# A change to a kernel

A Trainium2 kernel in raw Bass. Each change is traced through the code before it is run; then its result is given, and at the end why.

## The inputs

From the reference program:

~~~python
kernel_name = 'mk_prb_d1_jaxref_r8_14e9fd'
_drawn_inputs = setup_inputs
def setup_inputs(seed: int=0):
    np.random.seed(seed)
    _w = jnp.asarray
    def _L0_attn_setup():
        import jax, jax.numpy as jnp
        import numpy as np
        B, T = (4, 256)
        D_MODEL = 128
        N_HEADS = 8
        HEAD_DIM = 32
        KV_LRANK = 64
        def _orthogonalize_per_head(w):
            chunks = w.reshape(N_HEADS, HEAD_DIM, D_MODEL)
            def ns(m):
                A = m @ m.T
                Bm = 1.5 * jnp.eye(HEAD_DIM, dtype=m.dtype) - 0.5 * A
                return Bm @ m
            return jax.vmap(ns)(chunks).reshape(w.shape)
        key = jax.random.key(seed)
        ks = jax.random.split(key, 6)
        def lin(k, out_dim, in_dim):
            bound = 1.0 / np.sqrt(in_dim)
            return jax.random.uniform(k, (out_dim, in_dim), jnp.float32, -bound, bound)
        Wq = _orthogonalize_per_head(lin(ks[0], N_HEADS * HEAD_DIM, D_MODEL))
        return {'x': jax.random.normal(ks[1], (B, T, D_MODEL), jnp.float32), 'Wq': Wq, 'Wkv_down': lin(ks[2], KV_LRANK, D_MODEL), 'Wk_up': lin(ks[3], N_HEADS * HEAD_DIM, KV_LRANK), 'Wv_up': lin(ks[4], N_HEADS * HEAD_DIM, KV_LRANK), 'Wo': lin(ks[5], D_MODEL, N_HEADS * HEAD_DIM)}
    _L0_attn_in = _L0_attn_setup()
    def _L0_ffn_setup():
        import jax, jax.numpy as jnp
        import numpy as np
        TOP_K = 2
        key = jax.random.key(seed)
        ks = jax.random.split(key, 5)
        B, T, D, F, E = (2, 256, 128, 512, 8)
        x = jax.random.normal(ks[0], (B, T, D), dtype=jnp.float32)
        router_w = jax.random.normal(ks[1], (D, E + 1), dtype=jnp.float32) * 0.02
        router_b = jax.random.normal(ks[2], (E + 1,), dtype=jnp.float32) * 0.02
        w1 = jax.random.normal(ks[3], (E, D, F), dtype=jnp.float32) * 0.02
        w2 = jax.random.normal(ks[4], (E, F, D), dtype=jnp.float32) * 0.02
        return {'x': x, 'router_w': router_w, 'router_b': router_b, 'w1': w1, 'w2': w2}
    _L0_ffn_in = _L0_ffn_setup()
    _d = {'L0_attn_x': _L0_attn_in['x'], 'L0_attn_Wq': _L0_attn_in['Wq'], 'L0_attn_Wkv_down': _L0_attn_in['Wkv_down'], 'L0_attn_Wk_up': _L0_attn_in['Wk_up'], 'L0_attn_Wv_up': _L0_attn_in['Wv_up'], 'L0_attn_Wo': _L0_attn_in['Wo'], 'L0_ffn_router_w': _L0_ffn_in['router_w'], 'L0_ffn_router_b': _L0_ffn_in['router_b'], 'L0_ffn_w1': _L0_ffn_in['w1'], 'L0_ffn_w2': _L0_ffn_in['w2']}
    _x0 = _d['L0_attn_x']
    _d['L0_attn_x'] = jax.random.normal(jax.random.fold_in(jax.random.key(seed), 1), (4, 1024, 128), dtype=_x0.dtype)
    del _x0
    return _d
def setup_inputs(seed=0):
    import zlib
    import numpy as np
    out = dict(_drawn_inputs(seed))
    spreads = {}
    factors = {'L0_attn_Wq': 7.567,
     'L0_attn_Wkv_down': 7.632,
     'L0_attn_Wk_up': 7.562,
     'L0_attn_Wv_up': 6.046,
     'L0_attn_Wo': 6.062,
     'L0_ffn_router_b': 36.296,
     'L0_ffn_w1': 45.68,
     'L0_ffn_w2': 41.517,
     'L0_ffn_router_w': 8.0}
    for name, (base, spread) in spreads.items():
        noise = np.random.default_rng([zlib.crc32(name.encode()), seed]).standard_normal(out[name].shape)
        drawn = base * np.exp(spread * noise) if base else spread * noise
        out[name] = jnp.asarray(drawn.astype(out[name].dtype))
    for name, factor in factors.items():
        out[name] = (out[name] * factor).astype(out[name].dtype)
    return out
~~~

## The kernel

This version passes the check below.

~~~python
import concourse.bass as bass
from concourse import mybir
from contextlib import ExitStack
B, T, D = 4, 1024, 128
H, HD, R = 8, 32, 64
E, F = 8, 512
N = B * T
W = 512
CH = N // W
TILES = N // 128
G = 4
KC = T // 128
FC = F // 128
E1 = E + 1
EPS = 1e-5
SCALE = HD ** -0.5
fp32 = mybir.dt.float32
f32r = mybir.dt.float32r
ALU = mybir.AluOpType
ACT = mybir.ActivationFunctionType
AX = mybir.AxisListType
AB = 3
MAXES = [("max", u) for u in range(G * 4 * 2)] + [("turn", 0)]
def projections(latent):
    lat = [("latent", j) for j in range(2)] if latent else []
    return lat + [(k, j) for j in range(2) for k in ("q", "k")] + [("v", j) for j in range(2)]
def cut(units, sizes):
    out, at = [], 0
    for s in sizes:
        out.append(units[at:at + s])
        at += s
    assert at == len(units)
    return out
def group_steps(g, last):
    nxt = [] if last and g == 1 else projections(latent=(g == 1))
    one = cut(MAXES, [5, 0, 5, 6, 6, 5, 6, 0])
    one[1], one[2] = nxt[:-2], nxt[-2:] + one[2]
    two = [[] for _ in range(8)] if last and g == 1 else cut(MAXES, [4, 4, 5, 5, 5, 5, 5, 0])
    for steps in (one, two):
        steps[7] = [("out", 0)]
    return one + two
PROLOGUE = projections(latent=True) + MAXES
BESIDE_EXPERTS = cut(list(enumerate(PROLOGUE)), [2, 2, 2, 2, 0, 0, 0, 4, 4, 4, 4, 4, 4, 4, 4, 1])
AUX_BATCH = sum(len(s) for g in range(2) for s in group_steps(g, False))
assert AUX_BATCH % AB == 0
def numbered(first, last):
    at = len(PROLOGUE) - (not first)
    for g in range(2):
        for s, units in enumerate(group_steps(g, last)):
            k, out = 2 * g + s // 8, []
            for kind, j in units:
                if not (first and k == 0 and kind == "out"):
                    out.append((kind, j, at))
                    at += 1
            yield g, k, s % 8, out
LAST_OUT = max(no for _, _, _, us in numbered(False, True) for _, _, no in us) + 1
def places(units, n=6):
    return [units[len(units) * j // n:len(units) * (j + 1) // n] for j in range(n)]
def find(first, last, kind, j, k):
    return next(no for _, kk, _, us in numbered(first, last) for t, jj, no in us if (t, jj, kk) == (kind, j, k))
def build(nc, xn_d, xT_d, wqT_d, wdT_d, wkT_d, wvT_d, woT_d, rw_d, rb_d, w1_d, w2_d, out_d):
    gates_d = nc.dram_tensor("gates_d", (E1, TILES, 4, 32), fp32, kind="Internal").ap()
    ctx = ExitStack()
    with ctx:
        def sb(name, shape, dt=fp32, at=ctx):
            return at.enter_context(nc.sbuf_tensor(name, shape, dt))
        def sem(name):
            return ctx.enter_context(nc.semaphore(name))
        ident = sb("ident", [128, 128])
        ones = sb("ones", [128, HD])
        xhi = sb("xhi", [D, N], f32r)
        xlo = sb("xlo", [D, N], f32r)
        acc = sb("acc", [D, N])
        wq_f = sb("wq_f", [D, H * HD])
        wq_hi = sb("wq_hi", [D, H * HD], f32r)
        wq_lo = sb("wq_lo", [D, H * HD], f32r)
        wd_f = sb("wd_f", [D, R])
        wd_hi = sb("wd_hi", [D, R], f32r)
        wd_lo = sb("wd_lo", [D, R], f32r)
        wk = sb("wk", [R, H * HD])
        wv = sb("wv", [R, H * HD])
        wo = sb("wo", [128, 2, D])
        def stacks(i):
            return (sb(f"qst{i}", [3 * HD + 1, 2, G, W], f32r), sb(f"kst{i}", [3 * HD + 1, G, T], f32r))
        early = stacks(0)
        lat = sb("lat", [R, T])
        v = [sb(f"v{i}", [128, KC, 128]) for i in range(2)]
        halfmax = sb("halfmax", [128, 2, G * 4, 2])
        qmax = sb("qmax", [128, 2, G * 4])
        maxT = sb("maxT", [G * 4, 2, 128], f32r)
        with ExitStack() as part:
            gid = sb("gid", [128, N], at=part)
        q_hi = sb("q_hi", [128, T], f32r)
        q_lo = sb("q_lo", [128, T], f32r)
        k_hi = sb("k_hi", [128, T], f32r)
        k_lo = sb("k_lo", [128, T], f32r)
        with ExitStack() as part:
            mv = sb("mv", [128, TILES, 2], at=part)
            rstd = sb("rstd", [128, TILES], at=part)
            rw = sb("rw", [D, E1], at=part)
            rb = sb("rb", [128, 4, E1], at=part)
            prob = sb("prob", [128, TILES, E1], at=part)
            key = sb("key", [128, TILES, E1], at=part)
            pick = sb("pick", [128, TILES, E1], at=part)
            left = sb("left", [128, TILES, E1], at=part)
            rank = sb("rank", [128, TILES, E1], at=part)
            top = sb("top", [128, TILES], at=part)
            gates = sb("gates", [128, E1, TILES], at=part)
            gatesT = sb("gatesT", [128, E1, 32], at=part)
            gbc = sb("gbc", [128, 2, N // 2], at=part)
            w1_f = sb("w1_f", [D, F], at=part)
            w2_f = sb("w2_f", [128, FC, D], at=part)
            w1_hi = sb("w1_hi", [D, 2, F], f32r, at=part)
            w1_lo = sb("w1_lo", [D, 2, F], f32r, at=part)
            w2_hi = sb("w2_hi", [128, 2, FC, D], f32r, at=part)
            w2_lo = sb("w2_lo", [128, 2, FC, D], f32r, at=part)
            hf = sb("hf", [128, 2, W], at=part)
            yg = sb("yg", [D, 2, W], at=part)
            same = sb("same", [D, W], at=part)
            with ExitStack() as norm_part:
                x = sb("x", [128, TILES, D], at=norm_part)
                stats = sb("stats", [128, TILES, 6], at=norm_part)
                xTf = sb("xTf", [D, 2, W], at=norm_part)
            h_hi = sb("h_hi", [128, 2, FC, W], f32r, at=part)
            h_lo = sb("h_lo", [128, 2, FC, W], f32r, at=part)
        late = stacks(1)
        qst, kst = (early[0], late[0]), (early[1], late[1])
        P = [sb(f"P{i}", [128, G, W]) for i in range(4)]
        Psum = [sb(f"Psum{i}", [128, G, W]) for i in range(2)]
        oT = sb("oT", [128, W])
        denT = sb("denT", [128, W])
        rsmall = sb("rsmall", [128, W // 32])
        rden = sb("rden", [128, W])
        on = sb("on", [128, W])
        st = [ctx.enter_context(nc.psum_tensor(f"st{i}", [128, W], fp32)) for i in range(3)]
        aux = [ctx.enter_context(nc.psum_tensor(f"aux{i}", [128, W], fp32)) for i in range(AB)]
        ps_o = ctx.enter_context(nc.psum_tensor("ps_o", [128, W], fp32))
        ps_d = ctx.enter_context(nc.psum_tensor("ps_d", [128, W], fp32))
        up_ps = st + [ps_d]
        x_in = [sem(f"x_in{i}") for i in range(4)]
        res_in = sem("res_in")
        const_in = sem("const_in")
        zeroed = sem("zeroed")
        ident_set = sem("ident_set")
        chain = sem("chain")
        var_set = sem("var_set")
        std_set = sem("std_set")
        xn_set = sem("xn_set")
        recip_set = sem("recip_set")
        x_turned = sem("x_turned")
        xT_copied = sem("xT_copied")
        xlo_set = sem("xlo_set")
        logits_set = sem("logits_set")
        logits_read = sem("logits_read")
        w_hi_set = sem("w_hi_set")
        shifted = sem("shifted")
        exped = sem("exped")
        gates_set = sem("gates_set")
        gatesT_set = sem("gatesT_set")
        gates_out = sem("gates_out")
        gid_in = sem("gid_in")
        w_in = sem("w_in")
        gbc_in = [sem(f"gbc_in{i}") for i in range(2)]
        w_split = sem("w_split")
        up_done = sem("up_done")
        gelu_done = sem("gelu_done")
        hlo_done = sem("hlo_done")
        down_done = sem("down_done")
        yg_done = sem("yg_done")
        yg_added = sem("yg_added")
        same_a = sem("same_a")
        stack_ones = sem("stack_ones")
        ones_in = sem("ones_in")
        aux_ready = sem("aux_ready")
        aux_free = [sem(f"aux_free{i}") for i in range(AB)]
        hi_done = sem("hi_done")
        qmax_done = sem("qmax_done")
        stacked = [sem(f"stacked{i}") for i in range(2)]
        max_in = [sem(f"max_in{i}") for i in range(2)]
        st_ready = sem("st_ready")
        exp_done = sem("exp_done")
        pv_done = sem("pv_done")
        psum_done = sem("psum_done")
        den_done = sem("den_done")
        den_read = sem("den_read")
        rec_done = sem("rec_done")
        rden_set = sem("rden_set")
        o_copied = sem("o_copied")
        on_done = sem("on_done")
        out_done = sem("out_done")
        PAIRS = E // 2
        ITEMS = 2 * CH
        STACK = 16 * 6 * G
        CONSTS = 16 * 10
        def split3(out, w_hi, w_lo, m_hi, m_lo, start, stop):
            nc.tensor.matmul(out, w_hi, m_lo, start=start, stop=False)
            nc.tensor.matmul(out, w_lo, m_hi, start=False, stop=False)
            return nc.tensor.matmul(out, w_hi, m_hi, start=False, stop=stop)
        def sections(eng, batch):
            batch(0, True, False)
            with eng.Fori(1, B - 1) as b:
                batch(b, False, False)
            batch(B - 1, False, True)
        SUMS = KC - 2
        def absorbed(c):
            return (1, 1, 2, 3, 4, 4, 5, 6)[c]
        ST = G * KC
        def units_read(b, no):
            return AUX_BATCH // AB * b + no // AB + 1
        def wait_unit_read(eng, b, no):
            eng.wait_ge(aux_free[no % AB], units_read(b, no))
        block = ctx.enter_context(nc.Block())
        @block.sync
        def _(sp):
            xv = xn_d.rearrange("(t p) d -> p t d", p=128)
            for i in range(4):
                sp.dma_start(x[:, 8 * i:8 * i + 8, :], xv[:, 8 * i:8 * i + 8, :]).then_inc(x_in[i], 16)
            sp.dma_start(rw[:, :], rw_d).then_inc(const_in, 16)
            for t in range(4):
                sp.dma_start(rb[:, t, :], rb_d.partition_broadcast(128)).then_inc(const_in, 16)
            sp.dma_start(wq_f[:, :], wqT_d).then_inc(const_in, 16)
            sp.dma_start(wd_f[:, :], wdT_d).then_inc(const_in, 16)
            sp.dma_start(wk[:, :], wkT_d).then_inc(const_in, 16)
            sp.dma_start(wv[:, :], wvT_d).then_inc(const_in, 16)
            sp.dma_start(wo[:, :, :], woT_d.rearrange("(g p) d -> p g d", p=128)).then_inc(const_in, 16)
            sp.dma_start(w1_f[:, :], w1_d[0]).then_inc(w_in, 16)
            sp.dma_start(w2_f[:, :, :], w2_d[0].rearrange("(c p) d -> p c d", p=128)).then_inc(w_in, 16)
            sp.dma_start(acc[:, :], xT_d).then_inc(res_in, 16)
            sp.wait_ge(gatesT_set, 1)
            for a in range(4):
                sp.dma_start(gates_d[:, :, a, :].rearrange("e t p -> t e p"),
                             gatesT[32 * a:32 * a + 32, :, :]).then_inc(gates_out, 16)
            sp.wait_ge(gates_out, 64)
            rows = gates_d.rearrange("e t a p -> e (t a p)")
            def load_gates(e, half):
                src = rows[bass.ds(e, 1), N // 2 * half:N // 2 * (half + 1)].rearrange("e n -> (e n)")
                sp.dma_start(gbc[:, half, :], src.partition_broadcast(128)).then_inc(gbc_in[half], 16)
            load_gates(0, 0)
            sp.dma_start(gid[:, :], rows[E].partition_broadcast(128)).then_inc(gid_in, 16)
            load_gates(0, 1)
            def load_weights(e):
                sp.wait_ge(w_split, e)
                sp.dma_start(w1_f[:, :], w1_d[bass.ds(e, 1)].rearrange("e d f -> d (e f)")).then_inc(w_in, 16)
                sp.dma_start(w2_f[:, :, :],
                             w2_d[bass.ds(e, 1)].rearrange("e (c p) d -> p (e c) d", p=128)).then_inc(w_in, 16)
            def pair(p, last):
                for j in range(2):
                    e = 2 * p + j
                    if last and j == 1:
                        max_row(0, len(PROLOGUE) - 1, 0)
                        break
                    load_weights(e + 1)
                    for half in range(2):
                        sp.wait_ge(yg_done, 1 + CH * e + CH // 2 * (half + 1))
                        load_gates(e + 1, half)
                        if last and half == 0:
                            stack(0, PROLOGUE.index(("k", 1)), 0)
            def held(value):
                return value if isinstance(value, int) else sp.snap(value)
            def stack(b, no, par):
                wait_unit_read(sp, b, no)
                for h in range(G):
                    rows = slice(HD * h, HD * (h + 1))
                    for r, src in enumerate((k_hi, k_lo, k_hi)):
                        sp.dma_start(kst[par][HD * r:HD * (r + 1), h, :].bitcast(fp32),
                                     src[rows, :].bitcast(fp32)).then_inc(stacked[par], 16)
                    for r, src in enumerate((q_hi, q_hi, q_lo)):
                        sp.dma_start(qst[par][HD * r:HD * (r + 1), :, h, :].bitcast(fp32),
                                     src[rows, :].rearrange("p (a w) -> p a w", a=2)
                                     .bitcast(fp32)).then_inc(stacked[par], 16)
            def max_row(b, no, k):
                wait_unit_read(sp, b, no)
                par, half = (k % 4) // 2, k % 2
                sp.dma_start(qst[par][3 * HD:3 * HD + 1, half, :, :].rearrange("p h w -> p (h w)").bitcast(fp32),
                             maxT[:, k % 2, :].bitcast(fp32)).then_inc(max_in[k % 2], 16)
            def store(b, no, half):
                at = T * b + W * half if half == 0 or no == LAST_OUT else T * b - W
                at, count = held(at), held(units_read(b, no))
                sp.wait_ge(aux_free[no % AB], count)
                sp.dma_start(out_d[:, bass.ds(at, W)], acc[:, bass.ds(at, W)]).then_inc(out_done, 16)
            with sp.Fori(0, PAIRS - 1) as p:
                pair(p, False)
            pair(PAIRS - 1, True)
            sp.wait_ge(yg_added, 2 + CH * E)
            sp.dma_start(kst[1][3 * HD:3 * HD + 1, :, :].rearrange("p h t -> p (h t)").bitcast(fp32),
                         kst[0][3 * HD:3 * HD + 1, :, :].rearrange("p h t -> p (h t)").bitcast(fp32)
                         ).then_inc(ones_in, 16)
            def batch(b, first, last):
                def no(kind, j, k):
                    return find(first, last, kind, j, k)
                stack(b, no("k", 1, 0), 1)
                max_row(b, no("turn", 0, 0), 1)
                if not first:
                    store(b, no("out", 0, 0), 1)
                max_row(b, no("turn", 0, 1), 2)
                if not last:
                    stack(b, no("k", 1, 2), 0)
                max_row(b, no("turn", 0, 2), 3)
                if not last:
                    max_row(b, no("turn", 0, 3), 4)
                store(b, no("out", 0, 3), 0)
            sections(sp, batch)
            store(B - 1, LAST_OUT, 1)
            sp.wait_ge(out_done, 16 * CH)
        @block.gpsimd
        def _(pool):
            nc.gpsimd.memset(ident[:, :], 0.0).then_inc(zeroed, 1)
            nc.gpsimd.memset(ones[:, :], 1.0).then_inc(zeroed, 1)
            nc.gpsimd.iota(rank[:, :, :], pattern=[[0, TILES], [-1, E1]], base=2 * E1, channel_multiplier=0,
                           allow_small_or_imprecise_dtypes=True).then_inc(zeroed, 1)
            pool.wait_ge(zeroed, 3)
            nc.gpsimd.affine_select(out=ident[:, :], in_=ident[:, :], compare_op=ALU.not_equal, fill=1.0, base=0,
                                    pattern=[[-1, 128]], channel_multiplier=1).then_inc(ident_set, 1)
            pool.wait_ge(ident_set, 1)
            nc.gpsimd.memset(kst[0][3 * HD:3 * HD + 1, :, :].bitcast(fp32), 1.0).then_inc(stack_ones, 1)
            pool.sem_inc(yg_added, 2)
            pool.wait_ge(stack_ones, 1)
            pool.wait_ge(res_in, 16)
            def add_gated(m, k):
                pool.wait_ge(yg_done, 2 + m)
                pool.wait_ge(yg_added, 2 + m)
                cols = slice(W * (k % CH), W * (k % CH + 1))
                nc.gpsimd.tensor_tensor(acc[:, cols], acc[:, cols], yg[:, k % 2, :], ALU.add).then_inc(yg_added, 1)
            for k in range(ITEMS):
                add_gated(k, k)
                if k < CH:
                    cols = slice(W * k, W * (k + 1))
                    if k == 0:
                        pool.wait_ge(xlo_set, CH)
                        pool.wait_ge(gid_in, 16)
                    else:
                        pool.wait_ge(same_a, 3 * k)
                    nc.gpsimd.tensor_tensor(same[:, :], xhi[:, cols].bitcast(fp32), xlo[:, cols].bitcast(fp32),
                                            ALU.add).then_inc(same_a, 1)
                    pool.wait_ge(same_a, 3 * k + 1)
                    nc.gpsimd.tensor_tensor(same[:, :], same[:, :], gid[:, cols], ALU.mult).then_inc(same_a, 1)
                    pool.wait_ge(same_a, 3 * k + 2)
                    pool.wait_ge(yg_added, 3 + k)
                    nc.gpsimd.tensor_tensor(acc[:, cols], acc[:, cols], same[:, :], ALU.add).then_inc(same_a, 1)
                elif k == CH:
                    pool.wait_ge(same_a, 3 * CH)
            with pool.Fori(1, PAIRS) as p:
                for k in range(ITEMS):
                    add_gated(ITEMS * p + k, k)
            def accumulate(i, c, first):
                pool.wait_ge(exp_done, ST * i + G * (c + 1))
                total = Psum[c // 4]
                if c % 4 == 1:
                    if not first:
                        pool.wait_ge(den_done, 2 * i - 1 + c // 4)
                    other = P[(c - 1) % 4]
                else:
                    pool.wait_ge(psum_done, SUMS * i + absorbed(c) - 1)
                    other = total
                nc.gpsimd.tensor_tensor(total[:, :, :], other[:, :, :], P[c % 4][:, :, :], ALU.add).then_inc(psum_done, 1)
            def batch(b, first, last):
                for k in range(4):
                    for c in (1, 2, 3, 5, 6, 7):
                        accumulate(4 * b + k, c, first and k == 0)
            sections(pool, batch)
        @block.scalar
        def _(act):
            act.sem_inc(gelu_done, 4)
            def deviations(r):
                act.wait_ge(var_set, r + 1)
                tiles = slice(8 * r, 8 * r + 8)
                nc.scalar.activation(rstd[:, tiles], rstd[:, tiles], ACT.Sqrt).then_inc(std_set, 1)
            deviations(0)
            for c in range(CH):
                if c % 2 == 0 and c // 2 + 1 < 4:
                    deviations(c // 2 + 1)
                cols = slice(W * c, W * (c + 1))
                act.wait_ge(x_turned, c + 1)
                nc.scalar.copy(xhi[:, cols], aux[c % 2][:, :])
                if c >= 2:
                    act.wait_ge(logits_set, c - 1)
                nc.scalar.copy(xTf[:, c % 2, :], aux[c % 2][:, :]).then_inc(xT_copied, 1)
            act.wait_ge(shifted, 1)
            nc.scalar.activation(prob[:, :, :], prob[:, :, :], ACT.Exp).then_inc(exped, 1)
            def gelu(p, k, beside):
                m = ITEMS * p + k
                for c in range(FC):
                    u = FC * m + c
                    act.wait_ge(up_done, u + 1)
                    if c == 0:
                        act.wait_ge(down_done, m + 1)
                    act.wait_ge(hlo_done, u + 1)
                    src = up_ps[c][:, :]
                    nc.scalar.activation(h_hi[:, k % 2, c, :], src, ACT.Gelu)
                    nc.scalar.activation(hf[:, c % 2, :], src, ACT.Gelu).then_inc(gelu_done, 1)
                    for no, (kind, j) in beside[c]:
                        project(0, 0, kind, j, no)
            with act.Fori(0, PAIRS - 1) as p:
                for k in range(ITEMS):
                    gelu(p, k, [[]] * FC)
            def exps(b, first, last):
                for g, k, c, units in numbered(first, last):
                    i, start = 4 * b + k, first and k == 0
                    for h, us in enumerate(places(units)):
                        for kind, j, no in us:
                            project(b, g + 1, kind, j, no)
                        if h == G and c == 0 and not start:
                            copy_o(i - 1, first and k == 1)
                        if h >= G:
                            continue
                        u = ST * k + G * c + h
                        act.wait_ge(st_ready, 4 * ST * b + u + 1)
                        if h == 0 and not (start and c < 4):
                            act.wait_ge(pv_done, 8 * i + c - 3)
                            act.wait_ge(psum_done, SUMS * i + absorbed(c - 4) if c >= 4
                                        else SUMS * (i - 1) + absorbed(c + 4))
                        nc.scalar.activation(P[c % 4][:, h, :], st[u % 3][:, :], ACT.Exp,
                                             scale=SCALE).then_inc(exp_done, 1)
            def copy_o(i, start):
                act.wait_ge(pv_done, 8 * i + 8)
                if not start:
                    act.wait_ge(on_done, i)
                nc.scalar.copy(oT[:, :], ps_o[:, :]).then_inc(o_copied, 1)
            def project(b, g, kind, j, no):
                cols, par, bank = slice(W * j, W * (j + 1)), g % 2, no % AB
                if kind not in ("q", "k", "latent", "v"):
                    return
                act.wait_ge(aux_ready, AUX_BATCH * b + no + 1)
                if kind in ("q", "k"):
                    if j == 0 and g:
                        act.wait_ge(stacked[1 - par], STACK * (b + 1))
                    dst = q_hi if kind == "q" else k_hi
                    nc.scalar.copy(dst[:, cols], aux[bank][:, :]).then_inc(hi_done, 1)
                elif kind == "latent":
                    nc.scalar.copy(lat[:, cols], aux[bank][0:R, :]).then_inc(aux_free[bank], 1)
                else:
                    nc.scalar.copy(v[par][:, 4 * j:4 * j + 4, :],
                                   aux[bank][:, :].rearrange("p (t d) -> p t d", t=4)).then_inc(aux_free[bank], 1)
            for k in range(ITEMS):
                gelu(PAIRS - 1, k, places(BESIDE_EXPERTS[k], FC))
            act.wait_ge(yg_added, 2 + CH * E)
            sections(act, exps)
            act.wait_ge(pv_done, 8 * 4 * B)
            act.wait_ge(on_done, 4 * B - 1)
            nc.scalar.copy(oT[:, :], ps_o[:, :]).then_inc(o_copied, 1)
        @block.vector
        def _(dve):
            links = [0]
            def link(ins):
                links[0] += 1
                ins.then_inc(chain, 1)
                dve.wait_ge(chain, links[0])
            dve.sem_inc(hlo_done, 2)
            dve.sem_inc(yg_done, 1)
            def split_weights(e, par):
                dve.wait_ge(w_in, 32 * e + 32)
                nc.vector.tensor_copy(w1_hi[:, par, :], w1_f[:, :])
                nc.vector.tensor_copy(w2_hi[:, par, :, :], w2_f[:, :, :]).then_inc(w_hi_set, 1)
                dve.wait_ge(w_hi_set, e + 1)
                nc.vector.tensor_tensor(w1_lo[:, par, :], w1_f[:, :], w1_hi[:, par, :].bitcast(fp32), ALU.subtract)
                nc.vector.tensor_tensor(w2_lo[:, par, :, :], w2_f[:, :, :], w2_hi[:, par, :, :].bitcast(fp32),
                                        ALU.subtract).then_inc(w_split, 1)
            def moments(r):
                tiles = range(8 * r, 8 * r + 8)
                dve.wait_ge(x_in[r], 16)
                for t in tiles:
                    last = nc.vector.bn_stats(stats[:, t, :], x[:, t, :])
                link(last)
                for t in tiles:
                    last = nc.vector.bn_aggr(mv[:, t, :], stats[:, t, :])
                link(last)
                nc.vector.tensor_scalar(rstd[:, 8 * r:8 * r + 8], mv[:, 8 * r:8 * r + 8, 1], EPS, None,
                                        ALU.add).then_inc(var_set, 1)
            def invert_deviations(r):
                dve.wait_ge(std_set, r + 1)
                nc.vector.reciprocal(rstd[:, 8 * r:8 * r + 8], rstd[:, 8 * r:8 * r + 8]).then_inc(recip_set, 1)
                dve.wait_ge(recip_set, r + 1)
            def norm(c):
                for t in range(4 * c, 4 * c + 4):
                    last = nc.vector.tensor_scalar(x[:, t, :], x[:, t, :], mv[:, t, 0:1], rstd[:, t:t + 1],
                                                   ALU.subtract, ALU.mult)
                last.then_inc(xn_set, 1)
            def low_part(c):
                dve.wait_ge(xT_copied, c + 1)
                cols = slice(W * c, W * (c + 1))
                nc.vector.tensor_tensor(xlo[:, cols], aux[c % 2][:, :], xhi[:, cols].bitcast(fp32),
                                        ALU.subtract).then_inc(xlo_set, 1)
            def logits(c):
                dve.wait_ge(logits_set, c + 1)
                nc.vector.tensor_tensor(prob[:, 4 * c:4 * c + 4, :],
                                        (ps_o, ps_d)[c % 2][:, 0:4 * E1].rearrange("p (t e) -> p t e", t=4),
                                        rb[:, :, :], ALU.add).then_inc(logits_read, 1)
            moments(0)
            for r in range(4):
                if r + 1 < 4:
                    moments(r + 1)
                if r == 0:
                    dve.wait_ge(const_in, CONSTS)
                invert_deviations(r)
                for c in (2 * r, 2 * r + 1):
                    norm(c)
                    if c >= 1:
                        low_part(c - 1)
                    if c >= 2:
                        logits(c - 2)
            low_part(CH - 1)
            split_weights(0, 0)
            logits(CH - 2)
            logits(CH - 1)
            dve.wait_ge(logits_read, CH)
            wide = [128, TILES, E1]
            bc = top[:, :].unsqueeze(2).to_broadcast(wide)
            link(nc.vector.reduce_max(top[:, :], prob[:, :, :], AX.X))
            nc.vector.tensor_tensor(prob[:, :, :], prob[:, :, :], bc, ALU.subtract).then_inc(shifted, 1)
            dve.wait_ge(exped, 1)
            link(nc.vector.reduce_sum(top[:, :], prob[:, :, :], AX.X))
            link(nc.vector.reciprocal(top[:, :], top[:, :]))
            link(nc.vector.tensor_tensor(prob[:, :, :], prob[:, :, :], bc, ALU.mult))
            dve.wait_ge(ident_set, 1)
            def choose(src, onehot):
                link(nc.vector.reduce_max(top[:, :], src, AX.X))
                link(nc.vector.tensor_tensor(key[:, :, :], src, bc, ALU.is_equal))
                link(nc.vector.tensor_tensor(key[:, :, :], key[:, :, :], rank[:, :, :], ALU.mult))
                link(nc.vector.reduce_max(top[:, :], key[:, :, :], AX.X))
                link(nc.vector.tensor_tensor(onehot, key[:, :, :], bc, ALU.is_equal))
            choose(prob[:, :, :], pick[:, :, :])
            link(nc.vector.scalar_tensor_tensor(out=left[:, :, :], in0=pick[:, :, :], scalar=-2.0,
                                                in1=prob[:, :, :], op0=ALU.mult, op1=ALU.add))
            choose(left[:, :, :], key[:, :, :])
            link(nc.vector.tensor_tensor(key[:, :, :], key[:, :, :], pick[:, :, :], ALU.add))
            nc.vector.tensor_tensor(gates[:, :, :].rearrange("p e t -> p t e"), prob[:, :, :], key[:, :, :],
                                    ALU.mult).then_inc(gates_set, 1)
            dve.wait_ge(gates_set, 1)
            nc.vector.transpose(gatesT[:, :, :].rearrange("p e t -> p (e t)"),
                                gates[:, :, :].rearrange("p e t -> p (e t)")).then_inc(gatesT_set, 1)
            link(nc.vector.tensor_copy(wq_hi[:, :], wq_f[:, :]))
            link(nc.vector.tensor_copy(wd_hi[:, :], wd_f[:, :]))
            link(nc.vector.tensor_tensor(wq_lo[:, :], wq_f[:, :], wq_hi[:, :].bitcast(fp32), ALU.subtract))
            link(nc.vector.tensor_tensor(wd_lo[:, :], wd_f[:, :], wd_hi[:, :].bitcast(fp32), ALU.subtract))
            def gate(p, k):
                m, par, i = ITEMS * p + k, k // CH, k % CH
                dve.wait_ge(down_done, 3 + m)
                dve.wait_ge(yg_added, 1 + m)
                half, at = i // (CH // 2), W * (i % (CH // 2))
                if at == 0:
                    dve.wait_ge(gbc_in[half], 16 * (2 * p + par) + 16)
                nc.vector.tensor_tensor(yg[:, k % 2, :], ps_o[:, :], gbc[:, half, at:at + W],
                                        ALU.mult).then_inc(yg_done, 1)
            def pair(p, last):
                for k in range(ITEMS):
                    m = ITEMS * p + k
                    beside = places(BESIDE_EXPERTS[k] if last else [], FC)
                    for c in range(FC):
                        dve.wait_ge(gelu_done, 4 + FC * m + c + 1)
                        nc.vector.tensor_tensor(h_lo[:, k % 2, c, :], hf[:, c % 2, :],
                                                h_hi[:, k % 2, c, :].bitcast(fp32), ALU.subtract).then_inc(hlo_done, 1)
                        if c == 1 and k:
                            gate(p, k - 1)
                        for no, (kind, j) in beside[c]:
                            unit(0, 0, 0, kind, j, no)
                    if k % CH == 2 and not (last and k > CH):
                        split_weights(2 * p + k // CH + 1, (k // CH + 1) % 2)
                gate(p, ITEMS - 1)
            def unit(b, g, k, kind, j, no):
                bank = no % AB
                if kind in ("max", "turn", "out"):
                    dve.wait_ge(aux_ready, AUX_BATCH * b + no + 1)
                if kind == "max":
                    nc.vector.reduce_max(halfmax[:, k % 2, j // 2, j % 2:j % 2 + 1], aux[bank][:, :],
                                         AX.X).then_inc(aux_free[bank], 1)
                    if j == 2 * 4 * G - 1:
                        wait_unit_read(dve, b, no - 1)
                        wait_unit_read(dve, b, no)
                        nc.vector.tensor_tensor(qmax[:, k % 2, :], halfmax[:, k % 2, :, 0], halfmax[:, k % 2, :, 1],
                                                ALU.max).then_inc(qmax_done, 1)
                elif kind == "turn":
                    if not (isinstance(b, int) and b == 0 and k < 2):
                        dve.wait_ge(max_in[k % 2], 16 * (2 * b + k // 2))
                    nc.vector.tensor_scalar(maxT[:, k % 2, :], aux[bank][0:G * 4, 0:128], -1.0, None,
                                            ALU.mult).then_inc(aux_free[bank], 1)
                elif kind in ("q", "k"):
                    hi, lo = (q_hi, q_lo) if kind == "q" else (k_hi, k_lo)
                    dve.wait_ge(hi_done, 4 * (2 * b + g) + 2 * j + (1 if kind == "q" else 2))
                    cols = slice(W * j, W * (j + 1))
                    nc.vector.tensor_tensor(lo[:, cols], aux[bank][:, :], hi[:, cols].bitcast(fp32),
                                            ALU.subtract).then_inc(aux_free[bank], 1)
                elif kind == "out":
                    add(b, k - 2, bank)
            def invert(i):
                dve.wait_ge(den_done, 2 * i + 2)
                nc.vector.transpose(denT[:, :], ps_d[:, :]).then_inc(den_read, 1)
                dve.wait_ge(den_read, i + 1)
                nc.vector.reciprocal(rsmall[:, :], denT.rearrange("p (a b) -> p a b", b=32)[:, :, 0]).then_inc(rec_done, 1)
            def spread(i):
                dve.wait_ge(rec_done, i + 1)
                nc.vector.transpose(rden[:, :].rearrange("p (a b) -> p a b", b=32),
                                    rsmall[:, :].unsqueeze(2).to_broadcast([128, W // 32, 32])).then_inc(rden_set, 1)
            def normalise(i):
                dve.wait_ge(rden_set, i + 1)
                dve.wait_ge(o_copied, i + 1)
                nc.vector.tensor_tensor(on[:, :], oT[:, :], rden[:, :], ALU.mult).then_inc(on_done, 1)
            def add(b, k, bank):
                cols = bass.ds(T * b + W * (k % 2), W) if k >= 0 else bass.ds(T * b - W, W)
                nc.vector.tensor_tensor(acc[:, cols], acc[:, cols], aux[bank][:, :],
                                        ALU.add).then_inc(aux_free[bank], 1)
            def batch(b, first, last):
                for g, k, c, units in numbered(first, last):
                    i, start = 4 * b + k, first and k == 0
                    for q, us in enumerate(places(units)):
                        for kind, j, no in us:
                            unit(b, g + 1, k + 1, kind, j, no)
                        if q == 3 and 3 <= c < 6 and not start:
                            (invert, spread, normalise)[c - 3](i - 1)
            with dve.Fori(0, PAIRS - 1) as p:
                pair(p, False)
            pair(PAIRS - 1, True)
            sections(dve, batch)
            i = 4 * B - 1
            invert(i)
            spread(i)
            normalise(i)
            unit(B - 1, 2, 5, "out", 0, LAST_OUT)
        @block.tensor
        def _(pe):
            pe.sem_inc(down_done, 2)
            pe.wait_ge(ident_set, 1)
            pe.wait_ge(const_in, CONSTS)
            def router(c):
                pe.wait_ge(xT_copied, c + 1)
                for q in range(4):
                    last = nc.tensor.matmul((ps_o, ps_d)[c % 2][:, E1 * q:E1 * (q + 1)],
                                            xTf[:, c % 2, 128 * q:128 * q + 128], rw[:, :], start=True, stop=True)
                last.then_inc(logits_set, 1)
            for c in range(CH):
                pe.wait_ge(xn_set, c + 1)
                if c >= 2:
                    pe.wait_ge(xlo_set, c - 1)
                for q in range(4):
                    last = nc.tensor.transpose(aux[c % 2][:, 128 * q:128 * q + 128], x[:, 4 * c + q, :], ident[:, :])
                last.then_inc(x_turned, 1)
                if c >= 1:
                    if c >= 3:
                        pe.wait_ge(logits_read, c - 2)
                    router(c - 1)
            pe.wait_ge(logits_read, CH - 2)
            router(CH - 1)
            pe.wait_ge(xlo_set, CH)
            def up(p, k, beside):
                m, i, par = ITEMS * p + k, k % CH, k // CH
                if i == 0:
                    pe.wait_ge(w_split, 2 * p + par + 1)
                cols = slice(W * i, W * (i + 1))
                for c in range(FC):
                    if c == FC - 1 and k == 0:
                        pe.wait_ge(logits_read, CH)
                    pe.wait_ge(gelu_done, FC * m + c + 1)
                    w = slice(128 * c, 128 * c + 128)
                    split3(up_ps[c][:, :], w1_hi[:, par, w], w1_lo[:, par, w], xhi[:, cols], xlo[:, cols],
                           True, True).then_inc(up_done, 1)
                    for no, (kind, j) in beside[c]:
                        unit(0, 0, 0, kind, j, no)
            def down(p, k):
                m, par = ITEMS * p + k, k // CH
                pe.wait_ge(yg_done, m + 1)
                for c in range(FC):
                    pe.wait_ge(hlo_done, 2 + FC * m + c + 1)
                    last = split3(ps_o[:, :], w2_hi[:, par, c, :], w2_lo[:, par, c, :], h_hi[:, k % 2, c, :],
                                  h_lo[:, k % 2, c, :], c == 0, c == FC - 1)
                last.then_inc(down_done, 1)
            def unit(b, g, k, kind, j, no):
                out, par, b_of = aux[no % AB], g % 2, b + g // 2
                if not (g == 0 and no < AB):
                    wait_unit_read(pe, b, no - AB)
                cols = slice(W * j, W * (j + 1))
                if kind == "max":
                    hh, qt, kh = j // 8, (j // 2) % 4, j % 2
                    gp, half = (k // 2) % 2, k % 2
                    if j == 0:
                        pe.wait_ge(stacked[gp], STACK * (b + k // 4 + 1))
                        if k == 0:
                            pe.wait_ge(stack_ones, 1)
                        elif k == 2 and isinstance(b, int) and b == 0:
                            pe.wait_ge(ones_in, 16)
                    q0 = 128 * qt
                    nc.tensor.matmul(out[:, :], qst[gp][0:3 * HD, half, hh, q0:q0 + 128],
                                     kst[gp][0:3 * HD, hh, W * kh:W * kh + W], start=True,
                                     stop=True).then_inc(aux_ready, 1)
                elif kind == "turn":
                    pe.wait_ge(qmax_done, 4 * b + k + 1)
                    nc.tensor.transpose(out[0:G * 4, 0:128], qmax[:, k % 2, :], ident[:, :]).then_inc(aux_ready, 1)
                elif kind == "out":
                    pe.wait_ge(on_done, 4 * b + k - 1)
                    nc.tensor.matmul(out[:, :], wo[:, ((k - 2) % 4) // 2, :], on[:, :], start=True,
                                     stop=True).then_inc(aux_ready, 1)
                elif kind == "latent":
                    toks = bass.ds(T * b_of + W * j, W)
                    split3(out[0:R, :], wd_hi[:, :], wd_lo[:, :], xhi[:, toks], xlo[:, toks], True,
                           True).then_inc(aux_ready, 1)
                elif kind == "q":
                    toks = bass.ds(T * b_of + W * j, W)
                    w = slice(128 * par, 128 * par + 128)
                    split3(out[:, :], wq_hi[:, w], wq_lo[:, w], xhi[:, toks], xlo[:, toks], True,
                           True).then_inc(aux_ready, 1)
                elif kind == "k":
                    nc.tensor.matmul(out[:, :], wk[:, 128 * par:128 * par + 128], lat[:, cols], start=True,
                                     stop=True).then_inc(aux_ready, 1)
                else:
                    for q in range(4):
                        t = 4 * j + q
                        last = nc.tensor.matmul(out[:, 128 * q:128 * q + 128], lat[:, 128 * t:128 * t + 128],
                                                wv[:, 128 * par:128 * par + 128], start=True, stop=True)
                    last.then_inc(aux_ready, 1)
            def scores(b, k, c, h, first):
                gp, half, u = k // 2, k % 2, ST * k + G * c + h
                if not (first and u < 3):
                    pe.wait_ge(exp_done, 4 * ST * b + {0: -2, 1: -1, 2: -3}.get(u, u - 3) + 1)
                if c == 0 and h == 0:
                    pe.wait_ge(max_in[k % 2], 16 * (2 * b + k // 2 + 1))
                nc.tensor.matmul(st[u % 3][:, :], kst[gp][:, h, 128 * c:128 * c + 128], qst[gp][:, half, h, :],
                                 start=True, stop=True).then_inc(st_ready, 1)
            def values(i, k, c, start):
                pe.wait_ge(exp_done, ST * i + G * c + G)
                gp = k // 2
                if c == 0:
                    if not start:
                        pe.wait_ge(o_copied, i)
                for h in range(G):
                    rows = slice(HD * h, HD * (h + 1))
                    last = nc.tensor.matmul(ps_o[rows, :], v[gp][:, c, rows], P[c % 4][:, h, :], start=(c == 0),
                                            stop=(c == KC - 1), skip_group_check=True)
                last.then_inc(pv_done, 1)
            def denominators(i, j, start):
                pe.wait_ge(psum_done, SUMS * i + absorbed(4 * j + 3))
                if j == 0 and not start:
                    pe.wait_ge(den_read, i)
                for h in range(G):
                    rows = slice(HD * h, HD * (h + 1))
                    last = nc.tensor.matmul(ps_d[rows, :], ones[:, :], Psum[j][:, h, :], start=(j == 0), stop=(j == 1),
                                            skip_group_check=True)
                last.then_inc(den_done, 1)
            def lagging(i, k, c, first):
                k1 = (k - 1) % 4
                if c == 0:
                    if not first:
                        values(i - 1, k1, KC - 1, False)
                else:
                    values(i, k, c - 1, first)
            def sums(i, k, c, first):
                if c == 5:
                    denominators(i, 0, first)
                if c == 2 and not first:
                    denominators(i - 1, 1, False)
            def batch(b, first, last):
                for g, k, c, units in numbered(first, last):
                    i, start = 4 * b + k, first and k == 0
                    for place, us in enumerate(places(units)):
                        for kind, j, no in us:
                            unit(b, g + 1, k + 1, kind, j, no)
                        if place < G:
                            scores(b, k, c, place, first)
                        elif place == G:
                            lagging(i, k, c, start)
                        else:
                            sums(i, k, c, start)
            def pair(p, last):
                for k in range(ITEMS):
                    up(p, k, places(BESIDE_EXPERTS[k] if last else [], FC))
                    if k:
                        down(p, k - 1)
                down(p, ITEMS - 1)
            with pe.Fori(0, PAIRS - 1) as p:
                pair(p, False)
            pair(PAIRS - 1, True)
            pe.wait_ge(yg_done, 1 + E * CH)
            sections(pe, batch)
            i = 4 * B - 1
            values(i, 3, KC - 1, False)
            denominators(i, 1, False)
            unit(B - 1, 2, 5, "out", 0, LAST_OUT)
def kernel(L0_attn_x, L0_attn_Wq, L0_attn_Wkv_down, L0_attn_Wk_up, L0_attn_Wv_up, L0_attn_Wo, L0_ffn_router_w,
           L0_ffn_router_b, L0_ffn_w1, L0_ffn_w2):
    import numpy as np
    import concourse.bacc as bacc
    from concourse.bass_utils import run_bass_kernel_spmd
    x = np.ascontiguousarray(L0_attn_x).reshape(N, D)
    arrays = {
        "x_dram": x,
        "xT_dram": np.ascontiguousarray(x.T),
        "wqT_dram": np.ascontiguousarray(np.asarray(L0_attn_Wq).T),
        "wdT_dram": np.ascontiguousarray(np.asarray(L0_attn_Wkv_down).T),
        "wkT_dram": np.ascontiguousarray(np.asarray(L0_attn_Wk_up).T),
        "wvT_dram": np.ascontiguousarray(np.asarray(L0_attn_Wv_up).T),
        "woT_dram": np.ascontiguousarray(np.asarray(L0_attn_Wo).T),
        "rw_dram": np.ascontiguousarray(L0_ffn_router_w),
        "rb_dram": np.ascontiguousarray(L0_ffn_router_b),
        "w1_dram": np.ascontiguousarray(L0_ffn_w1),
        "w2_dram": np.ascontiguousarray(L0_ffn_w2),
    }
    nc = bacc.Bacc("TRN2", target_bir_lowering=False, num_devices=1)
    ins = [nc.dram_tensor(k, a.shape, mybir.dt.from_np(a.dtype), kind="ExternalInput").ap()
           for k, a in arrays.items()]
    out = nc.dram_tensor("outT", (D, N), fp32, kind="ExternalOutput").ap()
    build(nc, *ins, out)
    r = run_bass_kernel_spmd(nc, [arrays], core_ids=[0])
    return np.ascontiguousarray(np.asarray(r.results[0]["outT"]).T).reshape(B, T, D)
~~~

## The check

Each version is built for the chip and then run in the instruction-level simulator with its race detector on. The run must end, and the outputs must be finite and agree with the reference within bounds. A version can fail by a data race, a semaphore race, a deadlock, NaN or inf, wrong values, a read of memory that it has not written, or a refusal by the build. The simulator fills memory that was never written with NaN and refuses most reads of bytes that still belong to an earlier tile.

## Change 1, to the kernel above

~~~diff
--- before.py
+++ after.py
@@ -20,10 +20,14 @@
 ACT = mybir.ActivationFunctionType
 AX = mybir.AxisListType
 AB = 3
-MAXES = [("max", u) for u in range(G * 4 * 2)] + [("turn", 0)]
+EARLY = 4
+TURN_LAG = 2
+AHEAD = [("early", u) for u in range(EARLY)]
+MAXES = [("max", u) for u in range(EARLY, G * 4 * 2)]
 def projections(latent):
     lat = [("latent", j) for j in range(2)] if latent else []
-    return lat + [(k, j) for j in range(2) for k in ("q", "k")] + [("v", j) for j in range(2)]
+    return lat + [(k, j) for j in range(2) for k in ("q", "k")]
+VALUES = [("v", j) for j in range(2)]
 def cut(units, sizes):
     out, at = [], 0
     for s in sizes:
@@ -32,15 +36,21 @@
     assert at == len(units)
     return out
 def group_steps(g, last):
-    nxt = [] if last and g == 1 else projections(latent=(g == 1))
-    one = cut(MAXES, [5, 0, 5, 6, 6, 5, 6, 0])
-    one[1], one[2] = nxt[:-2], nxt[-2:] + one[2]
-    two = [[] for _ in range(8)] if last and g == 1 else cut(MAXES, [4, 4, 5, 5, 5, 5, 5, 0])
-    for steps in (one, two):
-        steps[7] = [("out", 0)]
+    nxt = not (last and g == 1)
+    qk = projections(latent=(g == 1)) if nxt else []
+    vs = VALUES if nxt else []
+    n = len(qk)
+    one = cut(qk + MAXES, [n, 2, 5, 5, 5, 5, 6, 0])
+    one[6] += vs[:1]
+    one[7] = [("turn", 0)] + (AHEAD[:2] if nxt else []) + [("out", 0)] + vs[1:] + (AHEAD[2:] if nxt else [])
+    if nxt:
+        two = cut(MAXES, [3, 4, 4, 4, 4, 4, 5, 0])
+        two[7] = [("turn", 0)] + AHEAD[:2] + [("out", 0)] + AHEAD[2:]
+    else:
+        two = [[] for _ in range(7)] + [[("out", 0)]]
     return one + two
-PROLOGUE = projections(latent=True) + MAXES
-BESIDE_EXPERTS = cut(list(enumerate(PROLOGUE)), [2, 2, 2, 2, 0, 0, 0, 4, 4, 4, 4, 4, 4, 4, 4, 1])
+PROLOGUE = projections(latent=True) + VALUES + [("max", u) for u in range(G * 4 * 2)] + AHEAD[:1] + [("turn", 0)] + AHEAD[1:]
+BESIDE_EXPERTS = cut(list(enumerate(PROLOGUE)), [4, 2, 2, 0, 0] + [3] * 7 + [4] * 4)
 AUX_BATCH = sum(len(s) for g in range(2) for s in group_steps(g, False))
 assert AUX_BATCH % AB == 0
 def numbered(first, last):
@@ -247,7 +257,7 @@
                 for j in range(2):
                     e = 2 * p + j
                     if last and j == 1:
-                        max_row(0, len(PROLOGUE) - 1, 0)
+                        max_row(0, PROLOGUE.index(("turn", 0)), 0)
                         break
                     load_weights(e + 1)
                     for half in range(2):
@@ -557,6 +567,8 @@
                         split_weights(2 * p + k // CH + 1, (k // CH + 1) % 2)
                 gate(p, ITEMS - 1)
             def unit(b, g, k, kind, j, no):
+                if kind == "early":
+                    kind, k = "max", k + 1
                 bank = no % AB
                 if kind in ("max", "turn", "out"):
                     dve.wait_ge(aux_ready, AUX_BATCH * b + no + 1)
@@ -663,6 +675,8 @@
                                   h_lo[:, k % 2, c, :], c == 0, c == FC - 1)
                 last.then_inc(down_done, 1)
             def unit(b, g, k, kind, j, no):
+                if kind == "early":
+                    kind, k = "max", k + 1
                 out, par, b_of = aux[no % AB], g % 2, b + g // 2
                 if not (g == 0 and no < AB):
                     wait_unit_read(pe, b, no - AB)
~~~

### Trace

1. Hunks in order.
 - Constants: `EARLY`, `TURN_LAG` (no use of it in the diff), `AHEAD`. `MAXES` now covers j = 4..31 and has no turn; `projections` loses v.
 - `group_steps`, `PROLOGUE`, `BESIDE_EXPERTS`: order and numbers of the units, so banks `no % AB` and counts of `aux_ready`, `aux_free`.
 - sync: `max_row(0, PROLOGUE.index(("turn", 0)), 0)`.
 - vector `unit`: "early" becomes "max" with k + 1, touching `halfmax`.
 - tensor `unit`: the same, reading `qst`, `kst` one attention block sooner.

2. Cuts. PROLOGUE: 6 projections, 2 v, 32 max, 1 early, turn, 3 early = 45. The sizes are 4+2+2+0+0+21+16 = 45, in 16 entries.
 - g = 0: `cut(qk + MAXES, [4,2,5,5,5,5,6,0])` has 4+28 = 32 units and the sizes sum to 32; plus v0, plus 7 in step 7, gives 40. `two` is 28+6 = 34. Total 74.
 - g = 1: 34+1+7+34 = 76.
 - `AUX_BATCH` = 150, divisible by 3.
 - Last g = 1: n = 0, 28 units, step 7 `[turn, out]`, then one out. Every assert holds.

3. Numbering. The first batch starts at 45 and leaves out one "out", so it ends at 193. Batch 1 starts at 150 + 44 = 194, so it continues without a gap. A last batch numbers 44..117, 118..147 and 148, and `LAST_OUT` is 149. Banks follow because 150 is a multiple of 3.

4. Which block does each early unit serve? Block k calls `unit(b, g + 1, k + 1, ...)`, so max serves k+1 and early serves k+2. Block 0 computes j 0..3 for block 2; block 1 computes max 4..31 for block 2. The prologue computes all of block 0 and the early part of block 1. Block 3's early has k = 5, slot 5 % 2 = 1, and the next batch's block 0 finishes k = 1, slot 1. In the last batch, blocks 0 and 1 supply the early parts for 2 and 3, and block 2 finishes 3. All 32 columns are written before each `qmax`.

5. Can an early max read a stack not yet filled? The wait stands under `if j == 0`, and early 0 has j = 0 with the raised k. At block 0, k = 2, gp = 1: `stacked[1] >= STACK * (b + 1)`. At block 2, k = 4, gp = 0: STACK*(b+2), met by `stack(b, no("k", 1, 2), 0)`. At block 3, k = 5: 5 // 4 = 1, again b+2. The prologue early has k = 1 and waits for one STACK. Later j are issued after that on the same queue. The `k == 2 ... ones_in` branch is reached too, by early 0 in block 0, well before the scores of block 2. Filled in each case.

6. Can a stack be overwritten while an early max reads it? Stack 1 is rewritten after k1 of block 0; its last max readers are units of block 2 (for k = 3) and its last scores are in block 3. Stack 0 is rewritten after k1 of block 2; its last readers are the scores of block 1. PE runs matmuls in program order, and sync waits for the read of the later k1 unit. `max_row` writes only partition 96, while max reads 0..95. These writes cannot meet those reads.

7. `halfmax`. The early part in block k writes slot k % 2, whose last reader was `qmax` for block k, made in block k-1. That block's turn waited `qmax_done`, and DVE waited for the turn's `aux_ready`. The `qmax` of block k+1 uses the other slot. The prologue's early 0 before the turn writes slot 1 while slot 0 is the one being used. At j = 31 the units no-1 and no are still max units (v0 follows j = 31), so those two waits guard the same neighbours, and the early columns were counted long before.

8. Projections in step 0, v in steps 6 and 7. `lat`: k0 waits for unit no-3, which is latent 0 in block 2; q1 waits for latent 1, before k1. The next latents come in block 2, after block 0's v1 matmuls on PE, and the ACT copy waits for a later `aux_ready`. `v[1]` is overwritten in block 0 from step 6; its last reader is `values(i - 1, k1, KC - 1, False)` in step 0. First use of the new `v[1]` is block 2, step 1; unit v1+3 on PE lies in block 1 and waits for the copy. In block 2, `v[0]` mirrors this with block 3. `q_hi` is held by `stacked[1 - par]`, and the order q0, k0, q1, k1 that `hi_done` counts is kept.

9. Deadlock beside the experts? DVE stops at c == 1 in `gate(p, k - 1)` until `down`, which PE issues after all of `up(p, k)`. So a PE unit at item k may need DVE reads only up to c = 0 of that item.
 - 4 per item: the unit at c = 3 needs the one at c = 0.
 - 3 per item (c = 1, 2, 3): all needs fall in earlier items.
 - k = 0: unit 3 needs unit 0, read by ACT at c = 0; there is no gate at k = 0.
 - k = 1: units 4 and 5 at c = 1, 3 need 1 and 2, both from k = 0. k = 2: 6 and 7 need 3 and 4.
 - k = 15: turn (41) at c = 0 needs `qmax` from unit 39, k = 14, c = 2. Early 3 (44) at c = 3 needs 41, read at c = 0.

 None of these closes a cycle.

10. Max now starts at k = 5 (unit 8), not 7. It needs `stacked[0]`; sync issues that after `yg_done` of item 3 (gate(3) runs on DVE at k = 4, and down(3) is issued before up(5)) and after unit 5 is read (k = 1). Sync's next wait, on item 7, lies behind the stack. PE only stalls.

11. Sync against step 7. Block 0: stack, turn, out, then block 1's turn. Block 2: stack, turn. Block 3: turn, out. This is the unit order in `numbered`. The prologue's `max_row` names unit 41, the turn, instead of the last unit. `find` for the last batch asks for turn at k = 2, and `one[7]` has it.

12. Step 0 in block 2: six units, one per place, cut alike on PE, ACT and DVE. At place 4 PE issues q1, then the last `values`; ACT copies q1, then `copy_o` waits for that `pv_done`. The orders agree. In step 7 the out unit waits `on_done`, set in step 5.

13. Aliased space. `q_hi` lies over `gid`, read only in pair 0; the q units move to items 0 and 1 of pair 3, still behind the `yg_added`, `yg_done`, `down_done` chain. `halfmax`, `lat`, `v` and the early stacks share no `part` space. Operands and shapes are unchanged.

14. Weighing. No fault was met. The riskiest new access is the early max reading a stack in the block that fills it, and `pe.wait_ge(stacked[gp], STACK * (b + k // 4 + 1))` closes it. The remaining doubt is an ordering over `halfmax` or a bank that the detector judges more strictly. The forecast is a pass.

Verdict before the run: it passes the check (chance of passing: 89 in 100).

### Result

The version passed the check.

## Why change 1 passed

A near version deadlocked:

~~~text
DeadlockException: Deadlock detected!
simulate(): machine quiescent with 7 timeline(s) still parked — deadlock:
  Core 0: PE waits for DVE, DVE waits for PE.
  The program has branches, so an instruction said to be still to come may never run.
  Core 0: PE is stuck at I-6904 (Matmult, kernel.py:699): qmax_done (Sem143) is 0 and must be >= 1. DVE I-4114 (TensorTensor, kernel.py:581) would add 1, but comes 6 instructions after I-4104, where DVE is stuck; 11 more instructions would add to it.
[cut]
~~~

From that version to this one:

~~~diff
--- before.py
+++ after.py
@@ -50,5 +50,5 @@
         two = [[] for _ in range(7)] + [[("out", 0)]]
     return one + two
-PROLOGUE = projections(latent=True) + VALUES + [("max", u) for u in range(G * 4 * 2)] + [("turn", 0)] + AHEAD
+PROLOGUE = projections(latent=True) + VALUES + [("max", u) for u in range(G * 4 * 2)] + AHEAD[:1] + [("turn", 0)] + AHEAD[1:]
 BESIDE_EXPERTS = cut(list(enumerate(PROLOGUE)), [4, 2, 2, 0, 0] + [3] * 7 + [4] * 4)
 AUX_BATCH = sum(len(s) for g in range(2) for s in group_steps(g, False))
~~~

The place most easily broken is the prologue turn beside the experts. In item k, DVE stops at `if c == 1 and k: gate(p, k - 1)` until `down(p, k - 1)` signals `down_done`, and PE issues that only after all of `up(p, k)`. So inside `up(p, k)`, PE must not need a DVE result that comes after that gate.

The last max is unit 39: item 14, c = 2. DVE makes `qmax` there, after the gate. In the near version the turn is unit 40, so PE meets it at c = 3 of the same `up`, before `down(p, 13)`. PE then waits for `qmax_done` while DVE waits for PE. The message shows PE at a Matmult with `qmax_done` 0, and the DVE adder 6 instructions behind I-4104. That I-4104 belongs to the gate is likely; the part of the message printed here does not name its wait.

`AHEAD[:1] + [("turn", 0)] + AHEAD[1:]` makes early 0 unit 40 and the turn unit 41, at item 15, c = 0. PE issues `down(p, 13)` after `up(p, 14)`, the gate opens, and DVE can make `qmax` without anything from `up(p, 15)`, where PE waits for it. Early 0 at item 14, c = 3 needs only unit 37, read at c = 0. The rule comes from the code's issue orders and waits.

The trace in hindsight. The forecast was right. Step 9 decided it: it states that a PE unit at item k may need DVE reads only up to c = 0, and it places the turn (41) at k = 15, c = 0, with its need at k = 14, c = 2. Recounting the 45 prologue units, the 150 of `AUX_BATCH`, the starts 45 and 194, `LAST_OUT` 149 and the places gives the same numbers. Step 14 named the early stack read as the riskiest access, while the near run shows the turn's place was the tighter one. Its doubt over `halfmax` or a bank is settled for the simulator only; a chip was not run.

To carry over. When units are renumbered and dealt out beside a loop where one engine blocks mid-item on work another issues after that item, check each unit's needs against the blocking point. Include the extra need of a unit such as the turn, which waits on a result of an earlier unit and not only on a free bank.
